# Whole residual block in raw Bass: a set-up phase with 16-token iterated attention, then a five-engine pipelined layernorm and FFN with hand-placed semaphores

A Trainium2 kernel in raw Bass, reviewed for correctness before it was run.

## The reference

~~~python
import numpy as np
import jax
import jax.numpy as jnp
def _softmax(x, axis=-1):
    return jax.nn.softmax(x, axis=axis)
def _gelu(x):
    return jax.nn.gelu(x, approximate=True)
def _silu(x):
    return jax.nn.silu(x)
def _sigmoid(x):
    return jax.nn.sigmoid(x)
def _layernorm(x, axis=-1, eps=1e-05):
    m = jnp.mean(x, axis=axis, keepdims=True)
    v = jnp.var(x, axis=axis, keepdims=True)
    return (x - m) / jnp.sqrt(v + eps)
def _scatter_add(tgt, idx, src, axis=0):
    return tgt.at[idx].add(src)
def _segment_sum(src, seg, n):
    return jax.ops.segment_sum(src, seg, n)
kernel_name = 'mk_prb_d1_jaxref_r2_8673b1'
def setup_inputs(seed: int=0):
    np.random.seed(seed)
    _w = jnp.asarray
    def _L0_attn_setup():
        import jax, jax.numpy as jnp
        import numpy as np
        DIMS, HEAD = (512, 16)
        HD = DIMS // HEAD
        MAX_ITER = 3
        B, T = (4, 1024)
        def _ln(x, w, eps=1e-05):
            m = jnp.mean(x, axis=-1, keepdims=True)
            v = jnp.var(x, axis=-1, keepdims=True)
            return (x - m) * jax.lax.rsqrt(v + eps) * w
        key = jax.random.key(seed)
        ks = jax.random.split(key, 10)
        n = lambda k, s: jax.random.normal(k, s, jnp.float32) * 0.02
        z = lambda s: jnp.zeros(s, jnp.float32)
        o = lambda s: jnp.ones(s, jnp.float32)
        return {'x': jax.random.normal(ks[0], (B, T, DIMS), jnp.float32), 'Wq': n(ks[1], (DIMS, DIMS)), 'bq': z((DIMS,)), 'Wk': n(ks[2], (DIMS, DIMS)), 'Wv': n(ks[3], (DIMS, DIMS)), 'bv': z((DIMS,)), 'Wo': n(ks[4], (DIMS, DIMS)), 'bo': z((DIMS,)), 'lna_w': o((DIMS,)), 'lnc_w': o((HD,)), 'lnd_w': o((HD,)), 'Wlq': n(ks[5], (HD, HD)), 'blq': z((HD,)), 'Wlk': n(ks[6], (HD, HD)), 'blk': z((HD,)), 'Wlv': n(ks[7], (HD, HD)), 'blv': z((HD,)), 'temp': jnp.float32(1.0), 'threshold': jnp.float32(0.01), 'factor': jnp.float32(0.1)}
    _L0_attn_in = _L0_attn_setup()
    def _L0_ffn_setup():
        import jax, jax.numpy as jnp
        import numpy as np
        D_MODEL = 512
        M = 64
        INNER = 16
        key = jax.random.key(seed)
        ks = jax.random.split(key, 9)
        def init(k, shape, fan_in):
            bound = 1.0 / np.sqrt(fan_in)
            return jax.random.uniform(k, shape, jnp.float32, -bound, bound)
        x = jax.random.normal(ks[0], (16, 2048, D_MODEL), dtype=jnp.float32)
        Win = init(ks[1], (D_MODEL, M), D_MODEL)
        bin_ = init(ks[2], (M,), D_MODEL)
        W1 = init(ks[3], (M, INNER), 1)
        b1 = init(ks[4], (M, INNER), 1)
        W2 = init(ks[5], (M, INNER), INNER)
        b2 = init(ks[6], (M,), INNER)
        Wout = init(ks[7], (M, D_MODEL), M)
        bout = init(ks[8], (D_MODEL,), M)
        return {'x': x, 'Win': Win, 'bin_': bin_, 'W1': W1, 'b1': b1, 'W2': W2, 'b2': b2, 'Wout': Wout, 'bout': bout}
    _L0_ffn_in = _L0_ffn_setup()
    _d = {'L0_attn_x': _L0_attn_in['x'], 'L0_attn_Wq': _L0_attn_in['Wq'], 'L0_attn_bq': _L0_attn_in['bq'], 'L0_attn_Wk': _L0_attn_in['Wk'], 'L0_attn_Wv': _L0_attn_in['Wv'], 'L0_attn_bv': _L0_attn_in['bv'], 'L0_attn_Wo': _L0_attn_in['Wo'], 'L0_attn_bo': _L0_attn_in['bo'], 'L0_attn_lna_w': _L0_attn_in['lna_w'], 'L0_attn_lnc_w': _L0_attn_in['lnc_w'], 'L0_attn_lnd_w': _L0_attn_in['lnd_w'], 'L0_attn_Wlq': _L0_attn_in['Wlq'], 'L0_attn_blq': _L0_attn_in['blq'], 'L0_attn_Wlk': _L0_attn_in['Wlk'], 'L0_attn_blk': _L0_attn_in['blk'], 'L0_attn_Wlv': _L0_attn_in['Wlv'], 'L0_attn_blv': _L0_attn_in['blv'], 'L0_attn_temp': _L0_attn_in['temp'], 'L0_attn_threshold': _L0_attn_in['threshold'], 'L0_attn_factor': _L0_attn_in['factor'], 'L0_ffn_Win': _L0_ffn_in['Win'], 'L0_ffn_bin_': _L0_ffn_in['bin_'], 'L0_ffn_W1': _L0_ffn_in['W1'], 'L0_ffn_b1': _L0_ffn_in['b1'], 'L0_ffn_W2': _L0_ffn_in['W2'], 'L0_ffn_b2': _L0_ffn_in['b2'], 'L0_ffn_Wout': _L0_ffn_in['Wout'], 'L0_ffn_bout': _L0_ffn_in['bout']}
    _x0 = _d['L0_attn_x']
    _d['L0_attn_x'] = jax.random.normal(jax.random.fold_in(jax.random.key(seed), 1), (4, 4096, 512), dtype=_x0.dtype)
    del _x0
    return _d
def reference(L0_attn_x, L0_attn_Wq, L0_attn_bq, L0_attn_Wk, L0_attn_Wv, L0_attn_bv, L0_attn_Wo, L0_attn_bo, L0_attn_lna_w, L0_attn_lnc_w, L0_attn_lnd_w, L0_attn_Wlq, L0_attn_blq, L0_attn_Wlk, L0_attn_blk, L0_attn_Wlv, L0_attn_blv, L0_attn_temp, L0_attn_threshold, L0_attn_factor, L0_ffn_Win, L0_ffn_bin_, L0_ffn_W1, L0_ffn_b1, L0_ffn_W2, L0_ffn_b2, L0_ffn_Wout, L0_ffn_bout):
    def _L0_attn_ref(x, Wq, bq, Wk, Wv, bv, Wo, bo, lna_w, lnc_w, lnd_w, Wlq, blq, Wlk, blk, Wlv, blv, temp, threshold, factor):
        import jax, jax.numpy as jnp
        import numpy as np
        DIMS, HEAD = (512, 16)
        HD = DIMS // HEAD
        MAX_ITER = 3
        B, T = (4, 1024)
        def _ln(x, w, eps=1e-05):
            m = jnp.mean(x, axis=-1, keepdims=True)
            v = jnp.var(x, axis=-1, keepdims=True)
            return (x - m) * jax.lax.rsqrt(v + eps) * w
        Bn, Tn, D = x.shape
        H, hd = (HEAD, HD)
        temp0 = jax.lax.stop_gradient(temp)
        thr = jax.lax.stop_gradient(threshold)
        fac = jax.lax.stop_gradient(factor)
        scale = hd ** (-0.25)
        xn = _ln(x, lna_w)
        q = (xn @ Wq.T + bq) * scale
        k = xn @ Wk.T * scale
        v = xn @ Wv.T + bv
        shp = lambda t: t.reshape(Bn, Tn, H, hd).transpose(0, 2, 1, 3)
        q, k, v = (shp(q), shp(k), shp(v))
        E = H
        sm_scale = 1.0 / float(np.sqrt(hd))
        qcur, kcur, vcur = (q, k, v)
        prev = jnp.zeros_like(q)
        attn_out = jnp.zeros_like(q)
        done = jnp.asarray(False)
        for it in range(MAX_ITER):
            ql = qcur[:, :, :E] @ Wlq.T + blq
            kl = kcur[:, :, :E] @ Wlk.T + blk
            vl = vcur[:, :, :E] @ Wlv.T + blv
            t_it = temp0 + 0.005 * it
            tscale = jnp.where((t_it != 1.0) & (t_it > 0), jax.lax.rsqrt(t_it), 1.0)
            qs = _ln(ql, lnc_w) * tscale
            ks_ = _ln(kl, lnd_w)
            logits = jnp.einsum('bhqd,bhkd->bhqk', qs, ks_) * sm_scale
            ai = jnp.einsum('bhqk,bhkd->bhqd', jax.nn.softmax(logits, axis=-1), vl)
            iter_out = jnp.zeros_like(qcur).at[:, :, :E].set(ai)
            diff = jnp.mean(jnp.abs(iter_out - prev))
            attn_out = jnp.where(done, attn_out, iter_out)
            done = done | (diff < thr + fac * diff) & (it > 0)
            prev = iter_out
            qcur = qcur + iter_out
            kcur, vcur = (kl, vl)
        out = attn_out.transpose(0, 2, 1, 3).reshape(Bn, Tn, D)
        return out @ Wo.T + bo
    def _L0_ffn_ref(x, Win, bin_, W1, b1, W2, b2, Wout, bout):
        import jax, jax.numpy as jnp
        import numpy as np
        D_MODEL = 512
        M = 64
        INNER = 16
        s = jnp.einsum('btd,dm->btm', x, Win) + bin_
        h = jax.nn.relu(s[..., None] * W1 + b1)
        g = jnp.einsum('btmh,mh->btm', h, W2) + b2
        out = jnp.einsum('btm,md->btd', g, Wout) + bout
        return out
    x = L0_attn_x
    xn = _layernorm(x, axis=-1)
    x = x + _L0_attn_ref(xn, L0_attn_Wq, L0_attn_bq, L0_attn_Wk, L0_attn_Wv, L0_attn_bv, L0_attn_Wo, L0_attn_bo, L0_attn_lna_w, L0_attn_lnc_w, L0_attn_lnd_w, L0_attn_Wlq, L0_attn_blq, L0_attn_Wlk, L0_attn_blk, L0_attn_Wlv, L0_attn_blv, L0_attn_temp, L0_attn_threshold, L0_attn_factor) + _L0_ffn_ref(xn, L0_ffn_Win, L0_ffn_bin_, L0_ffn_W1, L0_ffn_b1, L0_ffn_W2, L0_ffn_b2, L0_ffn_Wout, L0_ffn_bout)
    return x
_drawn_inputs = setup_inputs
def setup_inputs(seed=0):
    import zlib
    import numpy as np
    out = dict(_drawn_inputs(seed))
    spreads = {'L0_attn_bq': (0.0, 0.8),
     'L0_attn_bv': (0.0, 0.8),
     'L0_attn_bo': (0.0, 0.1),
     'L0_attn_lna_w': (1.0, 0.6),
     'L0_attn_lnc_w': (1.0, 0.6),
     'L0_attn_lnd_w': (1.0, 0.6),
     'L0_attn_blq': (0.0, 0.8),
     'L0_attn_blk': (0.0, 0.8),
     'L0_attn_blv': (0.0, 0.8)}
    factors = {'L0_attn_Wq': 8.0,
     'L0_attn_Wk': 8.0,
     'L0_attn_Wv': 8.0,
     'L0_attn_Wo': 8.0,
     'L0_attn_Wlq': 8.0,
     'L0_attn_Wlk': 8.0,
     'L0_attn_Wlv': 8.0,
     'L0_ffn_bin_': 22.101}
    for name, (base, spread) in spreads.items():
        noise = np.random.default_rng([zlib.crc32(name.encode()), seed]).standard_normal(out[name].shape)
        drawn = base * np.exp(spread * noise) if base else spread * noise
        out[name] = jnp.asarray(drawn.astype(out[name].dtype))
    for name, factor in factors.items():
        out[name] = (out[name] * factor).astype(out[name].dtype)
    return out
~~~

## The kernel

A first version; none has passed the check yet.

The reference slices attention on the token axis, so only the first 16 tokens of each batch take part. The kernel solves that small problem once in the set-up phase and adds it to the output with an accumulating DMA at the end. The remaining work is a software pipeline over 16 groups of 1024 tokens. It transposes, multiplies by a centred `Win`, scales by the inverse deviation, forms the per-channel ReLU sums, and projects with a high/low float32r split. x, S, G and the output use rings of three, and one counting semaphore serves each stage.

~~~python
from contextlib import ExitStack
import concourse.bass as bass
from concourse import mybir
F32 = mybir.dt.float32
F32R = mybir.dt.float32r
ACT = mybir.ActivationFunctionType
ALU = mybir.AluOpType
AX = mybir.AxisListType
P = 128
RING = 3
SLOTS = 8
EPS = 1e-5
ROUNDS = 3
def residual_block(nc, x, Wq, bq, Wk, Wv, bv, Wo, bo, lna_w, lnc_w, lnd_w, Wlq, blq, Wlk, blk, Wlv, blv,
                   temp, threshold, factor, Win, bin_, W1, b1, W2, b2, Wout, bout, out):
    B, T, D = x.shape
    M, INNER = W1.shape
    HD = Wlq.shape[0]
    H = D // HD
    DC = D // P
    TPP = 8
    BLK = TPP // 2 * P
    PAIR = 2 * BLK
    N_PAIRS = B * T // PAIR
    HK = INNER // 2
    assert 2 * M == P and HK == SLOTS and D == 512 and N_PAIRS >= 7
    x_v = x.rearrange("b (n p j) d -> (b n) p (j d)", p=P, j=TPP)
    out_v = out.rearrange("b (n p j) d -> (b n) p (j d)", p=P, j=TPP)
    ctx = ExitStack()
    with ctx:
        def sb(name, shape, dt=F32):
            return ctx.enter_context(nc.sbuf_tensor(name, shape, dt))
        def sem(name):
            return ctx.enter_context(nc.semaphore(name))
        pe, act, dve, pool, sp = nc.tensor, nc.scalar, nc.vector, nc.gpsimd, nc.sync
        x_sb = [sb(f"x{r}", [P, TPP * D]) for r in range(RING)]
        o_sb = [sb(f"o{r}", [P, TPP * D]) for r in range(RING)]
        xT = sb("xT", [P, DC, PAIR])
        S = [sb(f"S{r}", [P, PAIR]) for r in range(RING)]
        Hr = [sb(f"H{i}", [P, PAIR]) for i in range(4)]
        G = [sb(f"G{r}", [P, PAIR], F32R) for r in range(RING)]
        R = sb("R", [P, BLK])
        stats = sb("stats", [P, TPP, 6])
        dmean = sb("dmean", [P, TPP])
        m2 = sb("m2", [P, TPP])
        dm2 = sb("dm2", [P, TPP])
        veps = sb("veps", [P, TPP])
        rstd = sb("rstd", [P, TPP])
        rwide = sb("rwide", [P, TPP // 2, 2, M])
        ident = sb("ident", [P, P])
        istack = sb("istack", [P, M])
        nhalf = sb("nhalf", [P, 16])
        win = sb("win", [P, DC, M])
        w1c = sb("w1c", [P, HK])
        b1c = sb("b1c", [P, HK])
        w2c = sb("w2c", [P, HK])
        binc = sb("binc", [P, 1])
        b2c = sb("b2c", [P, 1])
        w2s = sb("w2s", [P, HK, M])
        wout_hi = sb("wout_hi", [P, D], F32R)
        wout_lo = sb("wout_lo", [P, D], F32R)
        bias_row = sb("bias_row", [P, D])
        ones_d = sb("ones_d", [P, P])
        bank = [ctx.enter_context(nc.psum_tensor(f"bank{i}", [P, 512], F32)) for i in range(8)]
        T_ps, s_ps, g_ps, o_ps = bank[0:2], bank[2], bank[3:6], bank[6:8]
        ld = [[sem(f"ld{r}{h}") for h in range(2)] for r in range(RING)]
        st = [[sem(f"st{r}{h}") for h in range(2)] for r in range(RING)]
        tr_done, ev_done = sem("tr_done"), sem("ev_done")
        sc_done = sem("sc_done")
        bn_done, var_done, rstd_done = sem("bn_done"), sem("var_done"), sem("rstd_done")
        rb_done, R_done, S_done = sem("rb_done"), sem("R_done"), sem("S_done")
        relu_done, g_done = sem("relu_done"), sem("g_done")
        hi_done, lo_done = sem("hi_done"), sem("lo_done")
        op_done, xc_done, add_done = sem("op_done"), sem("xc_done"), sem("add_done")
        count = {}
        line = {id(e): sem(f"line_{n}") for e, n in ((pe, "pe"), (act, "act"), (dve, "dve"), (pool, "pool"))}
        def tick(eng, ins):
            count[id(eng)] = count.get(id(eng), 0) + 1
            ins.then_inc(line[id(eng)], 1)
            return line[id(eng)], count[id(eng)]
        def after(eng, *marks):
            for s, v in marks:
                eng.wait_ge(s, v)
        dma_sems = {}
        def arrive(name, eng, *copies):
            s = sem(f"in_{name}")
            with nc.allow_non_contiguous_dma(reason="small parameters"):
                for dst, src in copies:
                    eng.dma_start(dst, src).then_inc(s, 16)
            return s, 16 * len(copies)
        col = lambda v: v.rearrange("(p o) -> p o", o=1)
        HALF = TPP // 2 * D
        def rows(view, n, h):
            c = slice(h * HALF, (h + 1) * HALF)
            return view[n, :, c] if isinstance(n, int) else view[bass.ds(n, 1), :, c].rearrange("o p m -> p (o m)")
        def load(q, m, h):
            n = RING * q + m
            if not isinstance(q, int) or q > 0:
                sp.wait_ge(xc_done, SLOTS * (n - RING) + 4 * (h + 1))
            sp.dma_start(x_sb[m][:, h * HALF:(h + 1) * HALF], rows(x_v, n, h)).then_inc(ld[m][h], 16)
        LT = H
        RW = B * LT
        xa = S[0][0:RW, 0:D]
        in_xa = arrive("xa", sp, *[(xa[b * LT:(b + 1) * LT, :], x[b, 0:LT, :]) for b in range(B)])
        w_nat = {}
        in_w = {}
        for i, (name, w) in enumerate((("q", Wq), ("k", Wk), ("v", Wv), ("o", Wo))):
            w_nat[name] = o_sb[i // 2][:, (i % 2) * DC * D:(i % 2 + 1) * DC * D].rearrange("p (c i) -> p c i", c=DC)
            in_w[name] = arrive(f"w{name}", sp, (w_nat[name], w.rearrange("(c p) i -> p c i", p=P)))
        load(0, 0, 0)
        load(0, 0, 1)
        NV = 5
        small = sb("small", [HD, 3 * HD + NV])
        in_small = arrive(
            "small", act,
            *[(small[:, i * HD:(i + 1) * HD], w) for i, w in enumerate((Wlq, Wlk, Wlv))],
            *[(small[:, 3 * HD + i:3 * HD + i + 1], col(v)) for i, v in enumerate((blq, blk, blv, lnc_w, lnd_w))])
        lna = S[0][0:RW, D:2 * D]
        in_lna = arrive("lna", act, (lna[:, :], lna_w.partition_broadcast(RW)))
        bqc = sb("bqc", [P, DC])
        bvc = sb("bvc", [P, DC])
        in_bq = arrive("bq", act, (bqc[:, :], bq.rearrange("(c p) -> p c", p=P)), (bvc[:, :], bv.rearrange("(c p) -> p c", p=P)))
        scal = sb("scal", [P, 3])
        in_scal = arrive("scal", act, *[(scal[:, i:i + 1], v.partition_broadcast(P)) for i, v in enumerate((temp, threshold, factor))])
        in_win = arrive("win", act, (win[:, :, :], Win.rearrange("(c p) m -> p c m", p=P)))
        in_ffn = arrive("ffn", act, *[
            cp for f in range(2) for cp in (
                (w1c[f * M:(f + 1) * M, :], W1[:, f * HK:(f + 1) * HK]),
                (b1c[f * M:(f + 1) * M, :], b1[:, f * HK:(f + 1) * HK]),
                (w2c[f * M:(f + 1) * M, :], W2[:, f * HK:(f + 1) * HK]),
                (binc[f * M:(f + 1) * M, :], col(bin_)),
                (b2c[f * M:(f + 1) * M, :], col(b2)))])
        wo2 = S[2][:, 0:D]
        in_wo2 = arrive("wo2", act, (wo2[0:M, :], Wout), (wo2[M:P, :], Wout))
        row1 = S[1][:, D:2 * D]
        in_rows = arrive("rows", act, (bias_row[:, :], bout.partition_broadcast(P)), (row1[:, :], bo.partition_broadcast(P)))
        for m in (1, 2):
            load(0, m, 0)
            load(0, m, 1)
        block4 = sb("block4", [P, P])
        cmask = sb("cmask", [P, RW])
        half2 = sb("half2", [P, 2])
        epsc = sb("epsc", [P, 1])
        z = tick(pool, pool.memset(ident[:, :], 0.0))
        tick(pool, pool.memset(nhalf[:, :], -0.5))
        tick(pool, pool.memset(epsc[:, :], EPS))
        tick(pool, pool.memset(ones_d[:, :], 1.0))
        tick(pool, pool.memset(cmask[:, :], 0.0))
        tick(pool, pool.memset(half2[:, :], 1.0))
        z = tick(pool, pool.memset(block4[:, :], 1.0))
        after(pool, z)
        mk_ident = tick(pool, pool.affine_select(out=ident[:, :], in_=ident[:, :], compare_op=ALU.not_equal, fill=1.0,
                                                 base=0, pattern=[[-1, P]], channel_multiplier=1))
        hpc = P // HD
        def band(ap, width, groups, inner, fill):
            after(pool, tick(pool, pool.affine_select(out=ap, in_=ap, compare_op=ALU.is_ge, fill=fill, base=0,
                                                      pattern=[[-width, groups], [0, inner]], channel_multiplier=1)))
            t = tick(pool, pool.affine_select(out=ap, in_=ap, compare_op=ALU.is_ge, fill=fill, base=width - 1,
                                              pattern=[[width, groups], [0, inner]], channel_multiplier=-1))
            after(pool, t)
            return t
        band(block4[:, :].rearrange("p (g i) -> p g i", g=hpc), HD, hpc, HD, 0.0)
        band(half2[:, :].rearrange("p (g i) -> p g i", g=2), P // 2, 2, 1, 0.0)
        for f in range(2):
            mk_pool = band(cmask[f * RW:(f + 1) * RW, :].rearrange("p (g i) -> p g i", g=B), LT, B, LT, -1e30)
        assert 2 * RW == P
        after(pe, mk_pool, in_win)
        for c in range(DC):
            mm = pe.matmul(bank[7][:, 0:M], ones_d[:, :], win[:, c, :], start=(c == 0), stop=(c == DC - 1))
        t = tick(pe, mm)
        wmean = sb("wmean", [P, M])
        after(dve, t, in_win, in_ffn, in_wo2, in_rows, mk_pool)
        t = tick(dve, dve.tensor_scalar(wmean[:, :], bank[7][:, 0:M], 1.0 / D, None, ALU.mult))
        t2 = tick(dve, dve.tensor_tensor(istack[:, :], ident[:, 0:M], ident[:, M:P], ALU.add))
        t3 = tick(dve, dve.tensor_scalar(b1tmp := sb("b1tmp", [P, HK])[:, :], w1c[:, :], binc[:, 0:1], None, ALU.mult))
        t4 = tick(dve, dve.tensor_copy(wout_hi[:, :], wo2[:, :]))
        tick(dve, dve.tensor_tensor(bias_row[:, :], bias_row[:, :], row1[:, :], ALU.add))
        after(dve, t4)
        tick(dve, dve.tensor_tensor(win[:, :, :], win[:, :, :], wmean[:, :].unsqueeze(1).to_broadcast([P, DC, M]), ALU.subtract))
        for k in range(HK):
            tick(dve, dve.tensor_scalar(w2s[:, k, :], istack[:, :], w2c[:, k:k + 1], None, ALU.mult))
        tick(dve, dve.tensor_tensor(b1c[:, :], b1tmp, b1c[:, :], ALU.add))
        consts = tick(dve, dve.tensor_tensor(wout_lo[:, :], wo2[:, :], wout_hi[:, :].bitcast(F32), ALU.subtract))
        SM = float(HD) ** -0.5
        QS = float(HD) ** -0.25
        flat = lambda t: t.rearrange("p a b -> p (a b)")
        mv = sb("mv", [RW, 8])
        ms = sb("ms", [RW, 16])
        xn = S[1][0:RW, 0:D]
        def row_norm(src, dst, marks):
            after(dve, *marks)
            a = tick(dve, dve.bn_stats(mv[:, 0:6], src))
            after(dve, a)
            a = tick(dve, dve.bn_aggr(ms[:, 0:2], mv[:, 0:6]))
            after(dve, a)
            a = tick(dve, dve.tensor_scalar(ms[:, 2:3], ms[:, 1:2], EPS, None, ALU.add))
            after(pool, a)
            a = tick(pool, pool.tensor_tensor(ms[:, 3:4], ms[:, 2:3], nhalf[0:RW, 0:1], ALU.pow))
            after(dve, a)
            return tick(dve, dve.tensor_scalar(dst, src, ms[:, 0:1], ms[:, 3:4], ALU.subtract, ALU.mult))
        a = row_norm(xa[:, :], xn[:, :], (in_xa, mk_pool))
        a = row_norm(xn[:, :], xa[:, :], (a,))
        after(dve, a, in_lna)
        xn_done = tick(dve, dve.tensor_tensor(xn[:, :], xa[:, :], lna[:, :], ALU.mult))
        W_T = [xT[:, u // 2, (u % 2) * D:(u % 2 + 1) * D] if u < 2 * DC else
               Hr[(u - 2 * DC) // 2][:, (u % 2) * D:(u % 2 + 1) * D] for u in range(4 * DC)]
        evacs = []
        for i, name in enumerate("qkvo"):
            after(pe, in_w[name], mk_ident)
            for ic in range(DC):
                u = i * DC + ic
                if u >= 4:
                    after(pe, evacs[u - 4])
                for oc in range(DC):
                    mm = pe.transpose(bank[u % 4][:, oc * P:(oc + 1) * P], w_nat[name][:, oc, ic * P:(ic + 1) * P], ident[:, :])
                t = tick(pe, mm)
                if u % 2:
                    after(act, t)
                    evacs.append(tick(act, act.activation(W_T[u], bank[u % 4][:, :], ACT.Copy)))
                else:
                    after(dve, t)
                    evacs.append(tick(dve, dve.tensor_copy(W_T[u], bank[u % 4][:, :])))
        xnT = S[2][:, D:D + DC * RW].rearrange("p (c r) -> p c r", c=DC)
        after(pe, xn_done)
        for c in range(DC):
            mm = pe.transpose(bank[4][:, c * RW:(c + 1) * RW], xn[:, c * P:(c + 1) * P], ident[0:RW, 0:RW])
        a = tick(pe, mm)
        after(act, a)
        a = tick(act, act.activation(flat(xnT[:, :, :]), bank[4][:, 0:DC * RW], ACT.Copy))
        after(pe, a, *evacs[-4:])
        CR = DC * RW
        for i in range(3):
            ps = bank[5] if i < 2 else bank[6]
            for oc in range(DC):
                at = (i % 2) * CR + oc * RW
                for ic in range(DC):
                    mm = pe.matmul(ps[:, at:at + RW], W_T[i * DC + ic][:, oc * P:(oc + 1) * P], xnT[:, ic, :],
                                   start=(ic == 0), stop=(ic == DC - 1))
        a = tick(pe, mm)
        qT = sb("qT", [P, DC, RW])
        kT = sb("kT", [P, CR])
        vT = sb("vT", [P, DC, 2, RW])
        wide = lambda c: c.unsqueeze(2).to_broadcast([P, DC, RW])
        chunks = lambda t: t.rearrange("p (c r) -> p c r", c=DC)
        after(dve, a, in_bq)
        t = tick(dve, dve.tensor_scalar(bqs := sb("bqs", [P, DC])[:, :], bqc[:, :], QS, None, ALU.mult))
        tick(dve, dve.tensor_scalar(kT[:, :], bank[5][:, CR:2 * CR], QS, None, ALU.mult))
        tick(dve, dve.tensor_tensor(vT[:, :, 0, :], chunks(bank[6][:, 0:CR]), wide(bvc[:, :]), ALU.add))
        after(dve, t)
        qkv_done = tick(dve, dve.scalar_tensor_tensor(qT[:, :, :], chunks(bank[5][:, 0:CR]), QS, wide(bqs), ALU.mult, ALU.add))
        tile4 = sb("tile4", [HD, P])
        t = tick(dve, dve.tensor_copy(tile4[:, :].rearrange("p (h d) -> p h d", h=hpc),
                                      ident[0:HD, 0:HD].unsqueeze(1).to_broadcast([HD, hpc, HD])))
        after(pe, t)
        after(pe, in_small, mk_pool)
        t = tick(pe, pe.matmul(bank[7][:, 0:3 * HD + NV], tile4[:, :], small[:, :], start=True, stop=True))
        rep = sb("rep", [P, 3 * HD + NV])
        centre = sb("centre", [P, P])
        avg = sb("avg", [P, P])
        nat = sb("nat", [P, 3, P])
        after(dve, t)
        t = tick(dve, dve.tensor_copy(rep[:, :], bank[7][:, 0:3 * HD + NV]))
        u = tick(dve, dve.tensor_scalar(avg[:, :], block4[:, :], 1.0 / HD, None, ALU.mult))
        after(dve, u)
        tick(dve, dve.tensor_tensor(centre[:, :], ident[:, :], avg[:, :], ALU.subtract))
        heads = lambda t: t.rearrange("p (h d) -> p h d", h=hpc)
        for i in range(3):
            t = tick(dve, dve.tensor_tensor(heads(nat[:, i, :]), rep[:, i * HD:(i + 1) * HD].unsqueeze(1).to_broadcast([P, hpc, HD]),
                                            heads(block4[:, :]), ALU.mult))
        after(pe, t)
        bd = sb("bd", [P, 4, P])
        for j, (i, rhs) in enumerate(((0, centre), (1, centre), (1, ident), (2, ident))):
            pe.matmul(bank[7][:, j * P:(j + 1) * P], nat[:, i, :], rhs[:, :], start=True, stop=True)
        t = tick(pe, pe.matmul(bank[4][:, 0:2], centre[:, :], rep[:, 3 * HD:3 * HD + 2], start=True, stop=True))
        after(dve, t)
        tick(dve, dve.tensor_copy(flat(bd[:, :, :]), bank[7][:, :]))
        bqk = sb("bqk", [P, 2])
        tick(dve, dve.tensor_copy(bqk[:, :], bank[4][:, 0:2]))
        blkv = rep[:, 3 * HD + 1:3 * HD + 3]
        hmask = sb("hmask", [P, hpc])
        tick(dve, dve.tensor_scalar(hmask[:, :], block4[:, ::HD], rep[:, 3 * HD + 4:3 * HD + 5], None, ALU.mult))
        tt = sb("tt", [P, 4, ROUNDS])
        for it in range(ROUNDS):
            t = tick(dve, dve.tensor_scalar(tt[:, 0, it:it + 1], scal[:, 0:1], 0.005 * it, None, ALU.add)) if it else None
            if it == 0:
                after(dve, in_scal)
                t = tick(dve, dve.tensor_copy(tt[:, 0, 0:1], scal[:, 0:1]))
        after(dve, t)
        t = tick(dve, dve.tensor_scalar(tt[:, 1, :], tt[:, 0, :], 0.0, None, ALU.is_gt))
        after(dve, t)
        t = tick(dve, dve.tensor_scalar(tt[:, 2, :], tt[:, 0, :], 1.0, None, ALU.subtract))
        after(dve, t)
        t = tick(dve, dve.tensor_tensor(tt[:, 2, :], tt[:, 2, :], tt[:, 1, :], ALU.mult))
        after(dve, t)
        t = tick(dve, dve.tensor_scalar(tt[:, 2, :], tt[:, 2, :], 1.0, None, ALU.add))
        after(pool, t)
        t = tick(pool, pool.tensor_tensor(tt[:, 3, :], tt[:, 2, :], nhalf[:, 0:ROUNDS], ALU.pow))
        after(dve, t)
        wq_it = sb("wq_it", [P, ROUNDS])
        round_consts = tick(dve, dve.tensor_scalar(wq_it[:, :], tt[:, 3, :], rep[:, 3 * HD + 3:3 * HD + 4], None, ALU.mult))
        qk = sb("qk", [P, 2, CR])
        sq = sb("sq", [P, 2 * CR])
        kbd = sb("kbd", [P, DC, hpc, RW])
        lg = sb("lg", [P, H // 2, RW])
        ex = sb("ex", [P, H // 2, RW])
        AT = sb("AT", [P, 4, P])
        Vbd = sb("Vbd", [P, H // 2, 2, HD])
        red = sb("red", [P, 3, H // 2])
        ai = [sb(f"ai{i}", [P, CR]) for i in range(ROUNDS)]
        dsum = sb("dsum", [P, 8])
        q_mark = kv_mark = qkv_done
        for it in range(ROUNDS):
            after(pe, q_mark, kv_mark, round_consts)
            pe.matmul(bank[0][:, 0:CR], bd[:, 0, :], flat(qT[:, :, :]), start=True, stop=True)
            pe.matmul(bank[0][:, CR:2 * CR], bd[:, 1, :], kT[:, :], start=True, stop=True)
            a = tick(pe, pe.matmul(bank[1][:, CR:2 * CR], bd[:, 3, :], vT[:, :, 0, :], start=True, stop=True))
            b = a
            b = tick(pe, pe.matmul(bank[1][:, 0:CR], bd[:, 2, :], kT[:, :], start=True, stop=True))
            after(dve, b)
            a = tick(dve, dve.tensor_tensor(qk[:, :, :], bank[0][:, :].rearrange("p (a c) -> p a c", a=2),
                                            bqk[:, :].unsqueeze(2).to_broadcast([P, 2, CR]), ALU.add))
            tick(dve, dve.tensor_scalar(kT[:, :], bank[1][:, 0:CR], blkv[:, 0:1], None, ALU.add))
            kv_mark = tick(dve, dve.tensor_scalar(vT[:, :, :, :], chunks(bank[1][:, CR:2 * CR]).unsqueeze(2).to_broadcast([P, DC, 2, RW]),
                                                  blkv[:, 1:2], None, ALU.add))
            after(act, a)
            a = tick(act, act.activation(sq[:, :], flat(qk[:, :, :]), ACT.Square))
            after(pe, a)
            a = tick(pe, pe.matmul(bank[2][:, :], avg[:, :], sq[:, :], start=True, stop=True))
            after(act, a)
            a = tick(act, act.activation(sq[:, :], bank[2][:, :], ACT.Sqrt, bias=epsc[:, 0:1]))
            after(pe, kv_mark)
            for c in range(DC):
                mm = pe.transpose(bank[3][:, c * P:(c + 1) * P], vT[:, c, :, :].rearrange("p a r -> p (a r)"), ident[:, :])
            v_mark = tick(pe, mm)
            after(dve, a)
            a = tick(dve, dve.reciprocal(sq[:, :], sq[:, :]))
            after(dve, a)
            a = tick(dve, dve.tensor_tensor(flat(qk[:, :, :]), flat(qk[:, :, :]), sq[:, :], ALU.mult))
            after(dve, a)
            tick(dve, dve.tensor_tensor(kbd[:, :, :, :], chunks(qk[:, 1, :]).unsqueeze(2).to_broadcast([P, DC, hpc, RW]),
                                        hmask[:, :].unsqueeze(1).unsqueeze(3).to_broadcast([P, DC, hpc, RW]), ALU.mult))
            a = tick(dve, dve.tensor_scalar(qk[:, 0, :], qk[:, 0, :], wq_it[:, it:it + 1], None, ALU.mult))
            after(pe, a)
            for c in range(DC):
                f, w = c // 2, c % 2
                mm = pe.matmul(bank[4][f * RW:(f + 1) * RW, w * CR:(w + 1) * CR], qk[:, 0, c * RW:(c + 1) * RW],
                               kbd[:, c, :, :], start=True, stop=True)
            a = tick(pe, mm)
            after(dve, v_mark)
            tick(dve, dve.tensor_tensor(Vbd[:, :, :, :], bank[3][:, :].rearrange("p (g a d) -> p g a d", a=2, d=HD),
                                        half2[:, :].unsqueeze(1).unsqueeze(3).to_broadcast([P, H // 2, 2, HD]), ALU.mult))
            after(dve, a)
            heads8 = lambda t: t.rearrange("p (h r) -> p h r", r=RW)
            a = tick(dve, dve.tensor_tensor(lg[:, :, :], heads8(bank[4][:, :]), cmask[:, :].unsqueeze(1).to_broadcast([P, H // 2, RW]), ALU.add))
            after(dve, a)
            a = tick(dve, dve.tensor_reduce(red[:, 0, :], lg[:, :, :], AX.X, ALU.max))
            after(dve, a)
            a = tick(dve, dve.tensor_tensor(lg[:, :, :], lg[:, :, :], red[:, 0, :].unsqueeze(2).to_broadcast([P, H // 2, RW]), ALU.subtract))
            after(act, a)
            a = tick(act, act.activation(flat(ex[:, :, :]), flat(lg[:, :, :]), ACT.Exp, scale=SM))
            after(dve, a)
            a = tick(dve, dve.tensor_reduce(red[:, 1, :], ex[:, :, :], AX.X, ALU.add))
            after(dve, a)
            a = tick(dve, dve.reciprocal(red[:, 2, :], red[:, 1, :]))
            after(dve, a)
            a = tick(dve, dve.tensor_tensor(ex[:, :, :], ex[:, :, :], red[:, 2, :].unsqueeze(2).to_broadcast([P, H // 2, RW]), ALU.mult))
            after(pe, a)
            for j in range(4):
                mm = pe.transpose(bank[5][:, j * P:(j + 1) * P], ex[:, 2 * j:2 * j + 2, :].rearrange("p a b -> p (a b)"), ident[:, :])
            a = tick(pe, mm)
            after(act, a)
            a = tick(act, act.activation(flat(AT[:, :, :]), bank[5][:, :], ACT.Copy))
            after(pe, a)
            for g in range(H // 2):
                f, j = g // 4, g % 4
                mm = pe.matmul(bank[6][(g % 2) * RW:(g % 2 + 1) * RW, (g // 2) * RW:(g // 2 + 1) * RW],
                               Vbd[:, g, :, :].rearrange("p a d -> p (a d)"), AT[:, j, f * RW:(f + 1) * RW], start=True, stop=True)
            a = tick(pe, mm)
            after(dve, a)
            ai_mark = tick(dve, dve.tensor_copy(ai[it][:, :], bank[6][:, 0:CR]))
            q_mark = tick(dve, dve.tensor_tensor(flat(qT[:, :, :]), flat(qT[:, :, :]), bank[6][:, 0:CR], ALU.add))
        after(dve, ai_mark)
        a = tick(dve, dve.tensor_tensor(sq[:, 0:CR], ai[1][:, :], ai[0][:, :], ALU.subtract))
        after(act, a)
        a = tick(act, act.activation(sq[:, CR:2 * CR], sq[:, 0:CR], ACT.Abs, accum_out=dsum[:, 0:1]))
        after(pe, a)
        a = tick(pe, pe.matmul(bank[7][:, 0:1], ones_d[:, :], dsum[:, 0:1], start=True, stop=True))
        after(dve, a)
        a = tick(dve, dve.tensor_scalar(dsum[:, 1:2], bank[7][:, 0:1], 1.0 / (B * H * T * HD), None, ALU.mult))
        after(dve, a)
        a = tick(dve, dve.tensor_scalar(dsum[:, 2:3], dsum[:, 1:2], scal[:, 2:3], scal[:, 1:2], ALU.mult, ALU.add))
        after(dve, a)
        a = tick(dve, dve.tensor_tensor(dsum[:, 3:4], dsum[:, 1:2], dsum[:, 2:3], ALU.is_lt))
        after(dve, a)
        a = tick(dve, dve.tensor_scalar(dsum[:, 4:5], dsum[:, 3:4], -1.0, 1.0, ALU.mult, ALU.add))
        after(dve, a)
        a = tick(dve, dve.tensor_scalar(ai[2][:, :], ai[2][:, :], dsum[:, 4:5], None, ALU.mult))
        after(dve, a)
        a = tick(dve, dve.scalar_tensor_tensor(ai[1][:, :], ai[1][:, :], dsum[:, 3:4], ai[2][:, :], ALU.mult, ALU.add))
        after(pe, a)
        for c in range(DC):
            mm = pe.matmul(bank[7][0:RW, :], ai[1][:, c * RW:(c + 1) * RW], W_T[3 * DC + c], start=(c == 0), stop=(c == DC - 1))
        a = tick(pe, mm)
        att = sb("att", [RW, D])
        after(act, a)
        att_done = tick(act, act.activation(att[:, :], bank[7][0:RW, :], ACT.Copy))
        def at(q, m):
            return RING * q + m
        def outside(q, m):
            return isinstance(q, int) and not 0 <= at(q, m) < N_PAIRS
        def positive(v):
            return not isinstance(v, int) or v > 0
        def wait(eng, s, v):
            if positive(v):
                eng.wait_ge(s, v)
        def transpose(q, m, k):
            c, b = k // 2, k % 2
            n = at(q, m)
            if k < 2:
                wait(pe, ld[m][k], 16 * (q + 1))
            wait(pe, ev_done, SLOTS * n + k - 1)
            for j in range(4):
                col0 = (4 * b + j) * D + c * P
                mm = pe.transpose(T_ps[k % 2][:, j * P:(j + 1) * P], x_sb[m][:, col0:col0 + P], ident[:, :])
            mm.then_inc(tr_done, 1)
        def evacuate(q, m, k):
            c, b = k // 2, k % 2
            n = at(q, m)
            wait(act, tr_done, SLOTS * n + k + 1)
            wait(act, sc_done, 4 * (n - 1) + c + 1)
            act.activation(xT[:, c, b * BLK:(b + 1) * BLK], T_ps[k % 2][:, :], ACT.Copy).then_inc(ev_done, 1)
        def s_product(q, m, c):
            n = at(q, m)
            wait(pe, ev_done, SLOTS * n + 2 * c + 2)
            if c == 0:
                wait(pe, S_done, 4 * n)
            for b in range(2):
                mm = pe.matmul(s_ps[b * M:(b + 1) * M, :], win[:, c, :], xT[:, c, b * BLK:(b + 1) * BLK],
                               start=(c == 0), stop=(c == DC - 1))
            mm.then_inc(sc_done, 1)
        def statistics(q, m, j):
            n = at(q, m)
            if j % 4 == 0:
                wait(dve, ld[m][j // 4], 16 * (q + 1))
            dve.bn_stats(stats[:, j, :], x_sb[m][:, j * D:(j + 1) * D]).then_inc(bn_done, 1)
        def variance(q, m):
            n = at(q, m)
            base = (TPP + 3) * n + TPP
            wait(dve, bn_done, base)
            dve.tensor_tensor(dmean[:, :], stats[:, :, 1], stats[:, :, 4], ALU.subtract).then_inc(bn_done, 1)
            dve.scalar_tensor_tensor(m2[:, :], stats[:, :, 2], D * EPS, stats[:, :, 5], ALU.add, ALU.add).then_inc(bn_done, 1)
            wait(dve, bn_done, base + 1)
            dve.scalar_tensor_tensor(dm2[:, :], dmean[:, :], 0.25, dmean[:, :], ALU.mult, ALU.mult).then_inc(bn_done, 1)
            wait(dve, bn_done, base + 3)
            dve.scalar_tensor_tensor(veps[:, :], m2[:, :], 1.0 / D, dm2[:, :], ALU.mult, ALU.add).then_inc(var_done, 1)
        def inv_std(q, m):
            n = at(q, m)
            wait(pool, var_done, n + 1)
            pool.tensor_tensor(rstd[:, :], veps[:, :], nhalf[:, 0:TPP], ALU.pow).then_inc(rstd_done, 1)
            wait(pool, rstd_done, 2 * n + 1)
            pool.tensor_tensor(rwide[:, :, :, :], rstd[:, :].rearrange("p (b j) -> p j b", b=2).unsqueeze(3)
                               .to_broadcast([P, TPP // 2, 2, M]),
                               ones_d[:, :].rearrange("p (b m) -> p b m", b=2).unsqueeze(1).to_broadcast([P, TPP // 2, 2, M]),
                               ALU.mult).then_inc(rstd_done, 1)
        def spread_rstd(q, m):
            n = at(q, m)
            wait(pe, rstd_done, 2 * n + 2)
            for j in range(4):
                mm = pe.transpose(g_ps[m][:, j * P:(j + 1) * P], rwide[:, j, :, :].rearrange("p b m -> p (b m)"), ident[:, :])
            mm.then_inc(rb_done, 1)
        def copy_rstd(q, m):
            n = at(q, m)
            wait(act, rb_done, n + 1)
            wait(act, S_done, 4 * n)
            act.activation(R[:, :], g_ps[m][:, :], ACT.Copy).then_inc(R_done, 1)
        def scale_s(q, m):
            n = at(q, m)
            wait(dve, sc_done, 4 * n + 4)
            wait(dve, R_done, n + 1)
            for b in range(2):
                for f in range(2):
                    dve.tensor_tensor(S[m][f * M:(f + 1) * M, b * BLK:(b + 1) * BLK], s_ps[b * M:(b + 1) * M, :],
                                      R[b * M:(b + 1) * M, :], ALU.mult).then_inc(S_done, 1)
        def relu(q, m, k):
            n = at(q, m)
            if k == 0:
                wait(act, S_done, 4 * n + 4)
            wait(act, g_done, SLOTS * n + k - 3)
            act.activation(Hr[k % 4][:, :], S[m][:, :], ACT.Relu, bias=b1c[:, k:k + 1], scale=w1c[:, k:k + 1]).then_inc(relu_done, 1)
        def sum_h(q, m, k):
            n = at(q, m)
            wait(pe, relu_done, SLOTS * n + k + 1)
            for b in range(2):
                mm = pe.matmul(g_ps[m][b * M:(b + 1) * M, :], w2s[:, k, :], Hr[k % 4][:, b * BLK:(b + 1) * BLK],
                               start=(k == 0), stop=(k == HK - 1))
            mm.then_inc(g_done, 1)
        def g_high(q, m):
            n = at(q, m)
            wait(act, g_done, SLOTS * n + SLOTS)
            for b in range(2):
                r = slice(b * M, (b + 1) * M)
                act.activation(G[m][r, b * BLK:(b + 1) * BLK], g_ps[m][r, :], ACT.Identity, bias=b2c[r, 0:1]).then_inc(hi_done, 1)
        def g_low(q, m):
            n = at(q, m)
            for b in range(2):
                wait(dve, hi_done, 2 * n + b + 1)
                r, o, cs = slice(b * M, (b + 1) * M), slice((1 - b) * M, (2 - b) * M), slice(b * BLK, (b + 1) * BLK)
                dve.scalar_tensor_tensor(G[m][o, cs], g_ps[m][r, :], b2c[r, 0:1], G[m][r, cs].bitcast(F32),
                                         ALU.add, ALU.subtract).then_inc(lo_done, 1)
        def project(q, m, j):
            n = at(q, m)
            if j == 0:
                wait(pe, lo_done, 2 * n + 2)
            wait(pe, add_done, SLOTS * n + j - 1)
            pe.matmul(o_ps[j % 2][:, :], G[m][:, j * P:(j + 1) * P], wout_hi[:, :], start=True, stop=False)
            pe.matmul(o_ps[j % 2][:, :], G[m][:, j * P:(j + 1) * P], wout_lo[:, :], start=False, stop=True).then_inc(op_done, 1)
        def add_bias(q, m, j):
            n = at(q, m)
            if j % 4 == 0:
                wait(pool, ld[m][j // 4], 16 * (q + 1))
                wait(pool, st[m][j // 4], 16 * q)
                wait(pool, tr_done, SLOTS * n + SLOTS)
            c = slice(j * D, (j + 1) * D)
            pool.tensor_tensor(o_sb[m][:, c], x_sb[m][:, c], bias_row[:, :], ALU.add).then_inc(xc_done, 1)
        def add(q, m, j):
            n = at(q, m)
            wait(dve, op_done, SLOTS * n + j + 1)
            wait(dve, xc_done, SLOTS * n + j + 1)
            c = slice(j * D, (j + 1) * D)
            dve.tensor_tensor(o_sb[m][:, c], o_sb[m][:, c], o_ps[j % 2][:, :], ALU.add).then_inc(add_done, 1)
        def store(q, m, h):
            n = at(q, m)
            wait(sp, add_done, SLOTS * n + 4 * (h + 1))
            sp.dma_start(rows(out_v, n, h), o_sb[m][:, h * HALF:(h + 1) * HALF]).then_inc(st[m][h], 16)
        S_PRODUCT = (3, 5, 7, 8)
        STATISTICS = ((0, 1), (2, 3), (), (4,), (), (5, 6), (7,), ())
        VARIANCE, INV_STD, SPREAD, COPY_R, SCALE = 7, 7, 8, 9, 10
        RELU, SUM_H, SPLIT, PROJECT, ADD, BIAS = 11, 12, 20, 21, 22, 8
        def run(stage, q, m, k, first, width=1):
            for back in range(4):
                j = k + SLOTS * back - first
                if 0 <= j < width:
                    mm = m - back
                    qq = q + mm // RING
                    if not outside(qq, mm % RING):
                        stage(qq, mm % RING, *((j,) if width > 1 else ()))
        def body(q, m):
            for k in range(SLOTS):
                run(transpose, q, m, k, 0, SLOTS)
                run(spread_rstd, q, m, k, SPREAD)
                run(sum_h, q, m, k, SUM_H, SLOTS)
                for c, slot in enumerate(S_PRODUCT):
                    run(lambda a, b: s_product(a, b, c), q, m, k, slot)
                run(project, q, m, k, PROJECT, SLOTS)
                run(evacuate, q, m, k, 0, SLOTS)
                run(copy_rstd, q, m, k, COPY_R)
                run(g_high, q, m, k, SPLIT)
                run(relu, q, m, k, RELU, SLOTS)
                run(scale_s, q, m, k, SCALE)
                run(g_low, q, m, k, SPLIT)
                for j in STATISTICS[k]:
                    run(lambda a, b: statistics(a, b, j), q, m, k, k)
                run(variance, q, m, k, VARIANCE)
                run(add, q, m, k, ADD, SLOTS)
                run(inv_std, q, m, k, INV_STD)
                run(add_bias, q, m, k, BIAS, SLOTS)
        after(pe, consts, att_done)
        after(act, consts)
        after(dve, consts)
        after(pool, consts)
        BODIES = N_PAIRS + 3
        LOOP = (N_PAIRS - RING) // RING
        for m in range(RING):
            body(0, m)
        with nc.Fori(1, 1 + LOOP, engines=[e.engine for e in (pe, act, dve, pool)]) as i:
            for m in range(RING):
                body(i, m)
        for b in range(RING * (1 + LOOP), BODIES):
            body(b // RING, b % RING)
        def traffic(q, m):
            qs, ms = q - 1, m
            ql, ml = q + (m + 2) // RING, (m + 2) % RING
            for h in range(2):
                if not outside(qs, ms):
                    store(qs, ms, h)
                if not outside(ql, ml) and (not isinstance(ql, int) or ql > 0):
                    load(ql, ml, h)
        LOOP_SP = (N_PAIRS - 2 - RING) // RING
        for m in range(RING):
            traffic(0, m)
        with sp.Fori(1, 1 + LOOP_SP) as i:
            for m in range(RING):
                traffic(i, m)
        for b in range(RING * (1 + LOOP_SP), BODIES):
            traffic(b // RING, b % RING)
        after(pool, att_done)
        for m in range(RING):
            for h in range(2):
                pool.wait_ge(st[m][h], 16 * len(range(m, N_PAIRS, RING)))
        acc = sem("acc")
        for b in range(B):
            pool.dma_start(out[b, 0:LT, :], att[b * LT:(b + 1) * LT, :], accum_op=ALU.add).then_inc(acc, 16)
        pool.wait_ge(acc, 16 * B)
_INS = ['L0_attn_x', 'L0_attn_Wq', 'L0_attn_bq', 'L0_attn_Wk', 'L0_attn_Wv', 'L0_attn_bv', 'L0_attn_Wo', 'L0_attn_bo',
        'L0_attn_lna_w', 'L0_attn_lnc_w', 'L0_attn_lnd_w', 'L0_attn_Wlq', 'L0_attn_blq', 'L0_attn_Wlk', 'L0_attn_blk',
        'L0_attn_Wlv', 'L0_attn_blv', 'L0_attn_temp', 'L0_attn_threshold', 'L0_attn_factor',
        'L0_ffn_Win', 'L0_ffn_bin_', 'L0_ffn_W1', 'L0_ffn_b1', 'L0_ffn_W2', 'L0_ffn_b2', 'L0_ffn_Wout', 'L0_ffn_bout']
def kernel(**inputs):
    import numpy as _np
    import concourse.bacc as _bacc
    from concourse import mybir as _mybir
    from concourse.bass_utils import run_bass_kernel_spmd as _run
    nc = _bacc.Bacc("TRN2", target_bir_lowering=False, num_devices=1)
    arrays, args = {}, []
    for name in _INS:
        a = _np.ascontiguousarray(_np.atleast_1d(inputs[name]))
        arrays[f"in_{name}_dram"] = a
        args.append(nc.dram_tensor(f"in_{name}_dram", a.shape, _mybir.dt.from_np(a.dtype), kind="ExternalInput").ap())
    shape = inputs['L0_attn_x'].shape
    args.append(nc.dram_tensor("out_0_dram", shape, _mybir.dt.float32, kind="ExternalOutput").ap())
    residual_block(nc, *args)
    r = _run(nc, [arrays], core_ids=[0])
    return r.results[0]["out_0_dram"]
~~~

## The check

The check is the build for the chip, then a run in the instruction-level simulator with its race detector on. The run must end, and the outputs must be finite and agree with the reference within bounds. The ways it can end:

A. it passes
B. a data race: two accesses to the same memory (SBUF, PSUM or DRAM) that nothing orders, a PSUM bank conflict among them
C. a semaphore race: a wait that different increments can meet, or an increment or clear that is not ordered with a wait and can change what the wait sees
D. deadlock or hang: instructions wait on each other for ever, whether the build finds the cycle, the simulator stops, or the run times out
E. NaN or inf turns up in an output or on the way
F. wrong values: finite, but they differ from the reference by more than the check allows
G. a read of memory that was never written or still holds another tile's data, or an access out of bounds
H. the build refuses the kernel: no space, an operand or instruction that the hardware rules do not allow, or a check of the builder such as low-precision accumulation
I. the chip stops the program with an error

## The review, before the run

**Ring reuse of `x_sb`.** SP reloads after `sp.wait_ge(xc_done, SLOTS * (n - RING) + 4 * (h + 1))`. `add_bias` waits `tr_done` at 8n+8, so the transposes have read. `inv_std` precedes it on Pool and waits `var_done`, so the bn_stats reads are covered too.

**`o_sb`.** Pool overwrites after `st >= 16*q`, and the store waits `add_done`. The weights parked there in set-up are read by PE before `tr_done` reaches 8. Safe.

**`xT`.** `evacuate` waits `4 * (n - 1) + c + 1` on `sc_done`, and `s_product` waits `8n+2c+2` on `ev_done`. Both match four products and eight evacuations per pair.

**`S`, `R`, `Hr`, `G`.**
- `scale_s(n)` follows `R_done`. ACT raises it at slot 9 of n, after the last ReLU of n-3 at slot -6.
- `R` is guarded by `S_done >= 4n`.
- `Hr[k%4]` is guarded by `8n+k-3`, which is exactly `sum_h(k-4)`.
- `G` is rewritten after `g_done` 8n+8. PE raises that after `project(n-3, 7)`.

**PSUM banks.**
- `spread_rstd(n)` reuses `g_ps[m]` after PE has passed `lo_done` for n-3 in `project`.
- `sum_h` starts after `relu_done`, hence after `copy_rstd`.
- `o_ps` waits `8n+j-1` on `add_done`, which is `add(j-2)`.

**Open groups in one bank.** `s_product` and `sum_h` keep two accumulation groups open in one bank, on partitions 0-63 and 64-127. The Trainium skill's PSUM page says a starting matmul clears bits only in the quadrants it writes. Neither group disturbs the other.

**Least trusted place.** `g_low` for b=0 may run on DVE while `g_high` for b=1 runs on ACT. Both read `g_ps[m]`, and nothing orders those two reads. They touch quadrants 0-1 and 2-3. The same PSUM page measured different quadrants of one bank as clean, so this fails only under a check by whole bank.

**DVE reuse on itself.** `variance` uses `bn_done` with base 11n+8. Waits at base+1 and base+3 cover its reads and free `stats`. `m2`, `dm2` and `veps` are rewritten only after `scale_s(n)` has waited `R_done`, which descends from `var_done`.

**Deadlock.** Every wait was placed by slot. Each one points to an earlier slot, or to the same slot on an engine whose wait does not come back (`evacuate` on `transpose`, `inv_std` on `variance`, `g_low` on `g_high`). SP in turn n needs only events in body n, the last at slot 7, while `add_bias(n)` needs its stores at slots 8 and 12.

**Trip counts.** The compute loop covers n=3..14, then static bodies 15..18. The SP loop covers 3..11, then 12..18. Loads stop at 15 and stores at 15. The final `st` waits count 6, 5 and 5 stores.

**Set-up phase.** Each same-engine read after write has an `after`, directly or through a later tick. Banks 0-3 wait `evacs[u - 4]`. vT's second half is written before the first transpose reads it.

**Attention layout.** Logit head 8f+4w+h agrees with `ex`. Vbd and AT pair heads 2g+a with 8f+2j+a. The result lands as chunk g//2, partition (g%2)·64+…, the same as qT. Selecting between rounds 1 and 2 on the round-1 difference matches `done`; the divisor uses T=4096.

**FFN numerics.** Centring `win` removes the mean. `veps` equals (M2e+M2o)/512 + δ²/4 + eps. `b1c` folds in `bin_`. `bias_row` is bout+bo. The high and low halves of G both meet duplicated Wout rows.

**Space.** About 204,000 bytes per partition, under 208 KiB. PSUM is exactly eight banks.

**Smaller doubts.** `kbd[:, c, :, :]` is a three-dimensional moving operand against a two-dimensional output; the element counts agree at 256. `cmask[f * RW:(f + 1) * RW, :]` needs affine_select to count channels from the slice's first partition. If it counted absolutely, the lower mask would be all -1e30 and the values wrong.

Chances: A 0.64, B 0.09, C 0.02, D 0.03, E 0.02, F 0.08, G 0.02, H 0.09, I 0.01.

Forecast: A.

## The result

The version passed the check.

## Why

The evidence is one passing run. No earlier try and no run with a part left out is shown, so the reasons below come from the code. The slips named are not run.

**Ring of x.** SP reloads a half only after `sp.wait_ge(xc_done, SLOTS * (n - RING) + 4 * (h + 1))`. Pool raises `xc_done` after `wait(pool, tr_done, SLOTS * n + SLOTS)`, and earlier on Pool `inv_std` has waited `var_done`, which follows all eight `bn_stats`. So one semaphore stands for three readers. Without the `tr_done` wait, a reload could overwrite tokens that PE was still transposing.

**PSUM ping-pong.** `wait(pe, ev_done, SLOTS * n + k - 1)` is met when evacuation k-2, the last user of `T_ps[k % 2]`, is done. `wait(pe, add_done, SLOTS * n + j - 1)` does the same for `o_ps`. One less in either would let PE write a bank that another engine still reads, for `T_ps` at least in the first pair, where no `sum_h` yet makes PE wait for ACT.

**One score bank.** `s_ps` has no ring. `wait(pe, S_done, 4 * n)` holds the first product of n until all four multiplies of n-1 are done. The multiplies sit at slot 2 of that body and the product at slot 3, so without the wait nothing would keep them apart.

**ReLU ring.** `wait(act, g_done, SLOTS * n + k - 3)` is the completion of `sum_h` k-4, the last reader of `Hr[k % 4]`. One less admits an overwrite during that matmul, at least in the last pair, where no `evacuate` makes ACT wait for PE.

**Single buffers of the deviation.** `rwide` has one copy. `inv_std(n)` waits `var_done`. `variance(n)` comes after `scale_s(n-1)` on DVE, which waits `R_done`, and that follows the transposes that read `rwide` for n-1. The chain runs through four engines, but it closes.

**Two groups in one bank.** `s_product` and `sum_h` start groups on partitions 0-63 and 64-127 of one bank. The split falls on a quadrant edge, so a start in one half does not clear the bits of the other.

**Loops.** Compute runs bodies 0-2, then 3-14 in the loop, then 15-18. SP runs 0-2, 3-11 and 12-18. With the three loads issued in the set-up, SP issues 16 loads and 16 stores per half, one for each of the 16 pairs that compute works. SP's turn n needs nothing later than slot 7 of body n, while Pool needs that turn's stores only at slots 8 and 12, so neither loop waits on itself.

**Last addition.** The accumulating DMA rewrites rows that stores have written. `pool.wait_ge(st[m][h], 16 * len(range(m, N_PAIRS, RING)))` asks for 6, 5 and 5 stores per half. `add_bias` has already made Pool wait for the stores of those rows (pairs 0, 4, 8 and 12); with no such wait an attention term could be lost.

**Not settled.** `g_low` for b=0 and `g_high` for b=1 both read `g_ps[m]` with nothing between them. The pass does not say whether the detector judges by quadrant, ignores two reads, or saw no overlap. The build accepted the three-dimensional `kbd` operand. The finite, matching output speaks for `affine_select` counting channels from the start of the slice, but attention touches only 64 of 16,384 rows and the bounds are not printed.

## On a chip

The pass leaves open real engine timing; no chip run is shown. The one pair of unordered reads in a PSUM bank falls in different quadrants, which the Trainium skill's PSUM page measured as clean on trn2.

## The review in hindsight

The forecast was right. What decided it was turning each wait into the exact earlier event it stands for, such as "`Hr[k%4]` is guarded by `8n+k-3`, which is exactly `sum_h(k-4)`", and then placing every wait by slot to rule out a cycle. The SP argument, turn n ending at slot 7 against stores needed at slots 8 and 12, closed a possible hang between SP and the compute loop.

There are small gaps. The single buffers `rstd` and `rwide` are not discussed, although the `R_done` chain quoted for `veps` covers them too. For `S`, the review rested on `R_done` and on ACT's own order: "after the last ReLU of n-3 at slot -6". That holds, and the code has a second reason: `g_high(n-3)` has by then made ACT wait `g_done`, which follows that ReLU's `relu_done`.

The place it trusted least, the two reads of `g_ps[m]`, did not fail; the run does not show which rule let it through. The doubts over `kbd` and `cmask` came to nothing.

## What to carry to other kernels

In a hand-synchronised pipeline, rewrite each wait value as "the completion of stage s, item i" and check that this item is the last reader or writer of the slot about to be reused. For a buffer with one copy, follow the semaphore chain through every engine back to its last reader. When two accumulation groups, each with its own starting matmul, are open at once in one PSUM bank on trn2, check that they lie in different 32-partition quadrants, because a starting matmul clears the written-bits of the whole bank in each quadrant it writes. Before an accumulating DMA, wait for every earlier write to the same rows.
